# A change to a kernel

A Trainium2 kernel in Tile for eight cores. Each change is traced through the code before it is run; then its result is given, and at the end why.

## The inputs

From the reference program:

~~~python
kernel_name = 'mk_adj_preln_d2_adj_r2_8f6950'
_drawn_inputs = setup_float32
def setup_float32(seed: int=0):
    np.random.seed(seed)
    _w = jnp.asarray
    def _rec_inputs():
        import jax
        import jax.numpy as jnp
        _gk = jax.random.key(0)
        x = -0.0005207 + 1.001 * jax.random.normal(jax.random.fold_in(_gk, 1), (2048, 128), jnp.float32)
        _a = jax.random.bernoulli(jax.random.fold_in(_gk, 2), 0.0078125, (2048, 2048))
        _af = _a.astype(jnp.float32)
        adj = _af
        return (x, adj)
    x, adj = _rec_inputs()
    def _L0_gnn_setup():
        import jax, jax.numpy as jnp
        import numpy as np
        N = 8192
        U = 128
        AVG_DEGREE = 32
        key = jax.random.key(0)
        kx, ka, kw = jax.random.split(key, 3)
        x = jax.random.normal(kx, (N, U), dtype=jnp.float32)
        adj = (jax.random.uniform(ka, (N, N)) < AVG_DEGREE / N).astype(jnp.float32)
        W = jax.random.normal(kw, (U, U), dtype=jnp.float32) * 0.05
        b = jnp.zeros((U,), dtype=jnp.float32)
        return {'x': x, 'adj': adj, 'W': W, 'b': b}
    _L0_gnn_all = _L0_gnn_setup()
    _L0_gnn_in = {k: v for k, v in _L0_gnn_all.items() if k in ('W', 'b')}
    del _L0_gnn_all
    def _L1_gnn_setup():
        import jax, jax.numpy as jnp
        import numpy as np
        N_NODE = 2048
        N_FEA_IN = 128
        N_FEA_OUT = 128
        key = jax.random.key(0)
        k_x, k_a, k_w, k_att = jax.random.split(key, 4)
        stdv_w = 1.0 / np.sqrt(N_FEA_OUT)
        stdv_a = 1.0 / np.sqrt(2 * N_FEA_OUT)
        X = jax.random.normal(k_x, (N_NODE, N_FEA_IN), dtype=jnp.float32)
        A = jax.random.uniform(k_a, (N_NODE, N_NODE), dtype=jnp.float32)
        W = jax.random.uniform(k_w, (N_FEA_IN, N_FEA_OUT), minval=-stdv_w, maxval=stdv_w, dtype=jnp.float32)
        a = jax.random.uniform(k_att, (1, 2 * N_FEA_OUT), minval=-stdv_a, maxval=stdv_a, dtype=jnp.float32)
        return {'X': X, 'A': A, 'W': W, 'a': a}
    _L1_gnn_all = _L1_gnn_setup()
    _L1_gnn_in = {k: v for k, v in _L1_gnn_all.items() if k in ('W', 'a')}
    del _L1_gnn_all
    return {'x': x, 'adj': adj, 'L0_gnn_W': _L0_gnn_in['W'], 'L0_gnn_b': _L0_gnn_in['b'], 'L1_gnn_W': _L1_gnn_in['W'], 'L1_gnn_a': _L1_gnn_in['a']}
def setup_float32(seed=0):
    import zlib
    import numpy as np
    out = dict(_drawn_inputs(seed))
    spreads = {'L0_gnn_b': (0.0, 0.1)}
    factors = {'L1_gnn_a': 6.568}
    for name, (base, spread) in spreads.items():
        noise = np.random.default_rng([zlib.crc32(name.encode()), seed]).standard_normal(out[name].shape)
        drawn = base * np.exp(spread * noise) if base else spread * noise
        out[name] = jnp.asarray(drawn.astype(out[name].dtype))
    for name, factor in factors.items():
        out[name] = (out[name] * factor).astype(out[name].dtype)
    return out
def setup_inputs():
    return {k: jnp.asarray(v).astype(jnp.bfloat16) for k, v in setup_float32(0).items()}
~~~

## The kernel

This version passes the check below.

~~~python
import concourse.bass as bass
from concourse import mybir
from concourse.masks import make_identity
P = 128
R = 8
BF = mybir.dt.bfloat16
F32 = mybir.dt.float32
ACT = mybir.ActivationFunctionType
ALU = mybir.AluOpType
ENG = mybir.EngineType
AX = mybir.AxisListType
G = [list(range(8))]
CORES = ("core_a", "core_b", "hbm")
def input_shard_spec():
    return {"x": (CORES, None), "adj": (CORES, None)}
def kernel(tc, ins, outs):
    nc = tc.nc
    out = outs[0]
    with tc.sbuf_pool(name="main", bufs=1) as pool, tc.psum_pool(name="ps", bufs=1) as psp:
        def sb(shape, dt, name):
            return pool.tile(shape, dt, name=name)
        def rot(shape, dt, tag, bufs, name):
            return pool.tile(shape, dt, tag=tag, bufs=bufs, name=name)
        banks = {"tp": 2, "vy": 2, "num": 4}
        def ps(shape, dt, tag, name):
            return psp.tile(shape, dt, tag=tag, bufs=banks[tag], name=name)
        g1_all = [sb([P, R, P], BF, f"g1_all{a}") for a in range(2)]
        z1_all = [sb([P, R, P], BF, f"z1_all{a}") for a in range(2)]
        e_all = sb([P, R, 2], BF, "e_all")
        s_all = sb([P, R, 4], F32, "s_all")
        ebc_all = sb([P, R, 256], BF, "ebc_all")
        xw_all = sb([P, R, 2, P], BF, "xw_all")
        y0_all = sb([P, R, P], BF, "y0_all")
        y1_all = [sb([P, R, 64], BF, f"y1_all{f}") for f in range(2)]
        o_cuts = [(0, 0, 16), (0, 16, 40), (0, 40, 64), (1, 0, 32), (1, 32, 64)]
        o_all = [sb([hi - lo, R, 2, P], BF, f"o_all{h}_{lo}") for h, lo, hi in o_cuts]
        shared = [*g1_all, *z1_all, e_all, s_all, ebc_all, xw_all, y0_all, *y1_all, *o_all]
        with tc.collective(
            replica_groups=G, shared_outs=[t[:] for t in shared], sems=len(shared)
        ) as cc, tc.manual_schedule(engines={ENG.PE, ENG.DVE, ENG.Activation, ENG.Pool, ENG.SP}):
            sem_of = {id(t): cc.sems[n] for n, t in enumerate(shared)}
            def gather(dst, src, pat, **sizes):
                gather_parts(dst, [(dst[:], src)], pat, **sizes)
            def gather_parts(tile, parts, pat, **sizes):
                sem = sem_of[id(tile)]
                inc = 0
                for dst, src in parts:
                    inc += cc.remote_dma_broadcast_einops(dst, src, remote_sem=sem, repeat=pat, sizes=sizes or None)
                cc.wait_inc(sem, inc, acquire=[tile[:]])
            nc.scalar.preload_act_table_set("silu_and_others")
            x_sb = sb([P, 2, P], BF, "x_sb")
            w0 = sb([P, P], BF, "w0")
            adj_v = ins["adj"][:, :].rearrange("(p a) k -> p a k", a=2)
            adj_sb = sb([P, 2, 2048], BF, "adj_sb")
            def load_adj(eng, c, lo, hi):
                eng.dma_start(out=adj_sb[:, c, lo:hi], in_=adj_v[:, c, lo:hi])
            nc.sync.dma_start(out=x_sb[:], in_=ins["x"][:, :].rearrange("(p a) f -> p a f", a=2))
            load_adj(nc.scalar, 0, 0, 512)
            nc.sync.dma_start(out=w0[:], in_=ins["L0_gnn_W"][:, :])
            load_adj(nc.scalar, 0, 512, 1280)
            load_adj(nc.sync, 0, 1280, 2048)
            load_adj(nc.scalar, 1, 0, 1024)
            load_adj(nc.sync, 1, 1024, 1536)
            load_adj(nc.scalar, 1, 1536, 2048)
            ident = sb([P, P], BF, "ident")
            make_identity(nc, ident[:])
            brow = sb([1, P], BF, "brow")
            nc.gpsimd.dma_start(out=brow[:], in_=ins["L0_gnn_b"][:].unsqueeze(0))
            junk_in = sb([P, 512], BF, "junk_in")
            nc.vector.memset(junk_in[:], 0.0)
            ones_row = sb([1, P], BF, "ones_row")
            nc.vector.memset(ones_row[:], 1.0)
            eps = sb([P, 1], F32, "eps")
            nc.vector.memset(eps[:], 1e-5)
            neg_half = sb([P, 2], F32, "neg_half")
            nc.vector.memset(neg_half[:], -0.5)
            tiny = sb([P, 1], F32, "tiny")
            nc.vector.memset(tiny[:], 1e-12)
            warm_n = [0]
            def warm(n):
                w = ps([P, 512], F32, "num", f"warm{warm_n[0]}")
                warm_n[0] += 1
                for _ in range(n):
                    nc.tensor.matmul(w[:], junk_in[:, :P], junk_in[:], start=True, stop=True)
            warm(6)
            class Norm:
                def __init__(self, src, tag):
                    self.src = src
                    self.st = [sb([P, 6], F32, f"st_{tag}{a}") for a in range(2)]
                    self.mv = sb([P, 2, 2], F32, f"mv_{tag}")
                    self.lv = sb([P, 2], F32, f"lv_{tag}")
                    self.rs = sb([P, 2], F32, f"rs_{tag}")
                    self.u = [sb([P, P], BF, f"u_{tag}{a}") for a in range(2)]
                def stats(self, a):
                    nc.vector.bn_stats(self.st[a][:], self.src[a])
                def aggr(self, a):
                    nc.vector.bn_aggr(self.mv[:, a, :], self.st[a][:])
                def center(self, a):
                    nc.vector.tensor_scalar(self.u[a][:], self.src[a], self.mv[:, a, 0:1], 0.0, ALU.subtract, ALU.max)
            n1 = Norm([x_sb[:, a, :] for a in range(2)], "l0")
            n1.stats(0)
            n1.stats(1)
            n1.aggr(0)
            n1.aggr(1)
            n1.center(0)
            nc.vector.tensor_scalar(n1.lv[:], n1.mv[:, :, 1], 1e-5, None, ALU.add)
            nc.gpsimd.tensor_tensor(n1.rs[:], n1.lv[:], neg_half[:], ALU.pow)
            n1.center(1)
            atq = [sb([P, 4, 2, P], BF, f"at{q}") for q in range(4)]
            at = [atq[n // 2][:, 2 * (n % 2):2 * (n % 2) + 2, :, :] for n in range(8)]
            def at_k(kt):
                return at[kt // 2][:, kt % 2, :, :].rearrange("p c i -> p (c i)")
            def a_transpose(q, c, eng):
                src = adj_sb[:, c, q * 512:(q + 1) * 512].rearrange("i (r p a) -> i r a p", r=2, a=2)
                tp = ps([P, 4, P], BF, "num", f"tp{q}{c}")
                for n in range(4):
                    nc.tensor.transpose(tp[:, n, :], src[:, n // 2, n % 2, :], ident[:])
                if eng is nc.vector:
                    nc.vector.tensor_copy(atq[q][:, :, c, :], tp[:])
                else:
                    nc.scalar.activation(atq[q][:, :, c, :], tp[:], ACT.Copy)
            tph = [ps([P, P], BF, "tp", f"tph{a}") for a in range(2)]
            u1t = [sb([P, P], BF, f"u1t{a}") for a in range(2)]
            gp = [ps([P, P], F32, "vy", f"gp{a}") for a in range(2)]
            g1 = [sb([P, P], BF, f"g1_{a}") for a in range(2)]
            for a in range(2):
                nc.tensor.transpose(tph[a][:], n1.u[a][:], ident[:])
                nc.vector.tensor_copy(u1t[a][:], tph[a][:])
            a_transpose(0, 0, nc.scalar)
            for a in range(2):
                nc.tensor.matmul(gp[a][:], u1t[a][:], w0[:], start=True, stop=True)
            nc.vector.tensor_scalar(g1[0][:], gp[0][:], n1.rs[:, 0:1], None, ALU.mult)
            gather(g1_all[0], g1[0][:], "R p f -> S p R f")
            nc.scalar.activation(g1[1][:], gp[1][:], ACT.Copy, scale=n1.rs[:, 1:2])
            gather(g1_all[1], g1[1][:], "R p f -> S p R f")
            a_transpose(1, 0, nc.scalar)
            w1x = sb([P, P + 2], BF, "w1x")
            nc.vector.memset(w1x[:1, :1], 0.0)
            bcol = sb([P, 1], BF, "bcol")
            nc.vector.memset(bcol[:1, :1], 0.0)
            nc.sync.dma_start(out=bcol[:], in_=ins["L0_gnn_b"][:].unsqueeze(1))
            nc.sync.dma_start(out=w1x[:, :P], in_=ins["L1_gnn_W"][:, :])
            a_bc = sb([P, 2, P], BF, "a_bc")
            nc.sync.dma_start(out=a_bc[:].rearrange("p t f -> p (t f)"), in_=ins["L1_gnn_a"][0, :].partition_broadcast(P))
            for q, c, eng in ((2, 0, nc.vector), (3, 0, nc.scalar), (0, 1, nc.vector), (1, 1, nc.scalar),
                              (2, 1, nc.vector), (3, 1, nc.vector)):
                a_transpose(q, c, eng)
            bf32 = sb([P, 1], F32, "bf32")
            nc.vector.tensor_copy(bf32[:], bcol[:])
            vt = [ps([P, P], F32, "tp", f"vt{c}") for c in range(2)]
            zp = [ps([P, P], F32, "vy", f"zp{c}") for c in range(2)]
            x1t = [sb([P, P], BF, f"x1t{c}") for c in range(2)]
            z1 = [sb([P, P], BF, f"z1_{c}") for c in range(2)]
            def layer1(c, kts):
                for kt in kts:
                    nc.tensor.matmul(vt[c][:], g1_all[kt % 2][:, kt // 2, :], at[kt // 2][:, kt % 2, c, :],
                                     start=kt == 0, stop=kt == 15)
            def project1(c):
                nc.tensor.matmul(zp[c][:], x1t[c][:], w0[:], start=True, stop=True)
                nc.vector.tensor_copy(z1[c][:], zp[c][:])
                gather(z1_all[c], z1[c][:], "R p f -> S p R f")
            layer1(0, range(0, 16, 2))
            layer1(1, range(0, 8, 2))
            layer1(0, range(1, 16, 2))
            nc.scalar.activation(x1t[0][:], vt[0][:], ACT.Silu, bias=bf32[:])
            layer1(1, [8, 10, 12, 14, 1, 3, 5, 7, 9, 11])
            project1(0)
            layer1(1, [13, 15])
            nc.scalar.activation(x1t[1][:], vt[1][:], ACT.Silu, bias=bf32[:])
            project1(1)
            v2 = [ps([P, P], F32, "tp", f"v2_{c}") for c in range(2)]
            for c in range(2):
                nc.tensor.matmul(v2[c][:], ones_row[:], brow[:], start=True, stop=False)
            warm(3)
            wtmp = [sb([P, P], F32, f"wtmp{t}") for t in range(2)]
            wcr = sb([P, 2], F32, "wcr")
            for t in range(2):
                nc.vector.tensor_tensor(wtmp[t][:], w1x[:, :P], a_bc[:, t, :], ALU.mult)
            for t in range(2):
                nc.vector.reduce_sum(wcr[:, t:t + 1], wtmp[t][:], axis=AX.X)
            nc.vector.tensor_copy(w1x[:, P:P + 2], wcr[:])
            for a in range(2):
                for c in range(2):
                    for r in range(R):
                        nc.tensor.matmul(v2[c][:], at[r][:, a, c, :], z1_all[a][:, r, :], start=False,
                                         stop=(a == 1 and r == R - 1))
            x2 = [sb([P, P], F32, f"x2_{a}") for a in range(2)]
            xr = [sb([P, P], F32, f"xr_{a}") for a in range(2)]
            n2 = Norm([t[:] for t in xr], "l1")
            def add_x(a):
                nc.vector.tensor_tensor(xr[a][:], x2[a][:], x_sb[:, a, :], ALU.add)
            for a in range(2):
                nc.scalar.activation(x2[a][:], v2[a][:], ACT.Silu)
            nc.scalar.preload_act_table_set("natural_log_exp_and_others")
            warm(4)
            add_x(0)
            n2.stats(0)
            add_x(1)
            n2.aggr(0)
            n2.stats(1)
            n2.center(0)
            n2.aggr(1)
            n2.center(1)
            nc.scalar.activation(n2.lv[:], n2.mv[:, :, 1], ACT.Ln, bias=eps[:])
            nc.scalar.activation(n2.rs[:], n2.lv[:], ACT.Exp, scale=-0.5)
            rs2, u2 = n2.rs, n2.u
            xres = [sb([P, P], F32, f"xres{h}") for h in range(2)]
            for h, lo, hi in o_cuts:
                for a in range(2):
                    p0 = 2 * lo + a * (hi - lo)
                    nc.sync.dma_start(out=xres[h][p0:p0 + hi - lo, :], in_=xr[a][64 * h + lo:64 * h + hi, :])
            tp2 = [ps([P, P], BF, "tp", f"tp2_{a}") for a in range(2)]
            u2t = [sb([P, P], BF, f"u2t{a}") for a in range(2)]
            sp = ps([P, 2, 2], F32, "num", "sp")
            for a in range(2):
                nc.tensor.transpose(tp2[a][:], u2[a][:], ident[:])
                nc.vector.tensor_copy(u2t[a][:], tp2[a][:])
            for a in range(2):
                nc.tensor.matmul(sp[:, a, :], u2t[a][:], w1x[:, P:P + 2], start=True, stop=True)
            z = sb([P, 2, 2], F32, "z")
            nc.vector.tensor_tensor(z[:], sp[:], rs2[:].unsqueeze(2).to_broadcast([P, 2, 2]), ALU.mult)
            def spread(dst, col):
                nc.tensor.matmul(dst, col.to_broadcast([P, P]), ident[:], start=True, stop=True)
            warm(3)
            e_own = sb([P, 2], BF, "e_own")
            nc.scalar.activation(e_own[:], z[:, :, 0], ACT.Exp, scale=0.99)
            gather(e_all, e_own[:], "R p i -> S p R i")
            s_own = sb([P, 4], F32, "s_own")
            nc.scalar.activation(s_own[:, 0:2], z[:, :, 1], ACT.Exp)
            nc.scalar.activation(s_own[:, 2:4], z[:, :, 1], ACT.Exp, scale=0.01)
            gather(s_all, s_own[:], "R p i -> S p R i")
            sr_own = sb([P, 2], BF, "sr_own")
            nc.scalar.activation(sr_own[:], z[:, :, 1], ACT.Exp, scale=0.99)
            xwp = ps([P, 2, P], F32, "tp", "xwp")
            for a in range(2):
                nc.tensor.matmul(xwp[:, a, :], u2t[a][:], w1x[:, :P], start=True, stop=True)
            xw = sb([P, 2, P], BF, "xw")
            for a in range(2):
                nc.scalar.activation(xw[:, a, :], xwp[:, a, :], ACT.Copy, scale=rs2[:, a:a + 1])
            gather(xw_all, xw[:], "R p a f -> S p R a f")
            warm(2)
            ebc0 = sb([P, 512], BF, "ebc0")
            eb0 = [ps([P, 256], F32, "vy", f"eb0{h}") for h in range(2)]
            eb = ps([P, 512], F32, "tp", "eb")
            for a in range(2):
                spread(eb0[0][:, a * P:a * P + P], e_all[:, 0, a:a + 1])
            for n in range(4):
                spread(eb[:, n * P:n * P + P], e_all[:, n // 2, n % 2:n % 2 + 1])
            nc.scalar.activation(ebc0[:], eb[:], ACT.Copy)
            for a in range(2):
                spread(eb0[1][:, a * P:a * P + P], e_all[:, 1, a:a + 1])
            ep = ps([P, 2, P], F32, "num", "ep")
            for a in range(2):
                spread(ep[:, a, :], e_own[:, a:a + 1])
            ebc_own = sb([P, 2, P], BF, "ebc_own")
            nc.scalar.activation(ebc_own[:], ep[:], ACT.Copy)
            gather(ebc_all, ebc_own[:].rearrange("p a i -> p (a i)"), "R p i -> S p R i")
            rp = ps([P, 2, P], F32, "num", "rp")
            for a in range(2):
                spread(rp[:, a, :], sr_own[:, a:a + 1])
            sr = sb([P, 256], BF, "sr")
            nc.scalar.activation(sr[:], rp[:].rearrange("p a i -> p (a i)"), ACT.Copy)
            ebc = [ebc0[:]] + [ebc_all[:, 2 * c:2 * c + 2, :].rearrange("p r i -> p (r i)") for c in range(1, 4)]
            ath = [sb([P, 2, 2, P], BF, f"ath{n}") for n in range(8)]
            for n in range(8):
                for h, lo, hi in o_cuts:
                    nc.gpsimd.tensor_copy(ath[n][:, :, h, 2 * lo:2 * hi].rearrange("p k (c i) -> p k c i", c=2),
                                          at[n][:, :, :, 64 * h + lo:64 * h + hi])
            dts = [[sb([P, 512], BF, f"d{c}_{k}") for k in range(16)] for c in range(4)]
            def make_d(c, kts):
                for kt in kts:
                    r, a = kt // 2, kt % 2
                    if (c, kt) == (0, 0):
                        pieces = [(dts[c][kt][:, h * 256:h * 256 + 256], eb0[h][:]) for h in range(2)]
                    else:
                        pieces = [(dts[c][kt][:], ebc[c])]
                    for dst, e in pieces:
                        nc.vector.tensor_scalar(dst, e, s_all[:, r, a:a + 1], s_all[:, r, 2 + a:3 + a], ALU.mult, ALU.max)
            e_f32 = sb([P, R, 2], F32, "e_f32")
            dns = {}
            def make_dn(r):
                dns[r] = rot([P, 2, 256], BF, "dn", 3, f"dn{r}")
                for a in range(2):
                    nc.vector.tensor_scalar(dns[r][:, a, :], sr[:], e_f32[:, r, a:a + 1], 1.0, ALU.mult, ALU.max)
            nums = {}
            atts = {}
            def full(r):
                return r, (0, 1), 0, 256
            def half(r, h, js=(0, 1)):
                return r, js, h * P, P
            def num_tile(u):
                r, js, i0, w = u
                nums[u] = ps([P, len(js), w], F32, "num", f"num{r}_{i0}_{js[0]}")
            def num_mm(u, kt):
                r, js, i0, w = u
                for n, a in enumerate(js):
                    j0 = (r % 2) * 256 + a * P
                    nc.tensor.matmul(nums[u][:, n, :], dts[r // 2][kt][:, j0:j0 + P], at_k(kt)[:, i0:i0 + w],
                                     start=(kt == 0 and n == 0), stop=kt == 15, skip_group_check=True)
            def make_rc(u):
                r, js, i0, w = u
                t = f"{len(js)}x{w}"
                lg = rot([P, len(js), w], F32, f"lg{t}", 2, f"lg{r}_{i0}_{js[0]}")
                nc.scalar.activation(lg[:], nums[u][:], ACT.Ln, bias=tiny[:])
                rc = rot([P, len(js), w], BF, f"rc{t}", 3, f"rc{r}_{i0}_{js[0]}")
                nc.scalar.activation(rc[:], lg[:], ACT.Exp, scale=-1.0)
                nums[u] = rc
            def make_att(u):
                r, js, i0, w = u
                atts[u] = rot([P, len(js), w], BF, f"att{len(js)}x{w}", 3, f"att{r}_{i0}_{js[0]}")
                nc.vector.tensor_tensor(atts[u][:], dns[r][:, js[0]:js[-1] + 1, i0:i0 + w], nums[u][:], ALU.mult)
            def y_mm(u):
                r, js, i0, w = u
                for off in range(0, w, P):
                    c2 = (i0 + off) // P
                    for n, a in enumerate(js):
                        nc.tensor.matmul(yps[c2][:], atts[u][:, n, off:off + P], xw_all[:, r, a, :],
                                         start=(r == 0 and a == 0), stop=(r == 7 and a == 1), skip_group_check=True)
            num_tile(full(0))
            num_tile(full(1))
            make_d(0, range(16))
            for kt in range(16):
                for r in range(2):
                    num_mm(full(r), kt)
            deg = sb([P, 8], F32, "deg")
            def degree(q):
                for c in range(2):
                    junk = rot([P, 512], BF, "junk", 2, f"junk{q}{c}")
                    nc.scalar.activation(junk[:], adj_sb[:, c, q * 512:(q + 1) * 512], ACT.Copy, accum_out=deg[:, c * 4 + q:c * 4 + q + 1])
            degree(0)
            degree(1)
            yps = [ps([P, P], F32, "vy", f"yp{c2}") for c2 in range(2)]
            def num_unit(u):
                num_tile(u)
                for kt in range(16):
                    num_mm(u, kt)
            def finish(u):
                make_rc(u)
                make_att(u)
                y_mm(u)
            make_d(1, range(16))
            nc.vector.tensor_copy(e_f32[:], e_all[:])
            num_unit(full(2))
            make_dn(0)
            finish(full(0))
            make_dn(1)
            finish(full(1))
            degree(2)
            make_d(2, range(8))
            num_unit(full(3))
            make_dn(2)
            finish(full(2))
            degree(3)
            make_d(2, range(8, 16))
            num_unit(full(4))
            make_dn(3)
            finish(full(3))
            make_d(3, range(8))
            num_unit(full(5))
            make_dn(4)
            finish(full(4))
            make_d(3, range(8, 16))
            degs = sb([P, 2], F32, "degs")
            nc.vector.reduce_sum(degs[:], deg[:].rearrange("p (c q) -> p c q", c=2), axis=AX.X)
            ysc = sb([P, 2], F32, "ysc")
            nc.vector.scalar_tensor_tensor(ysc[:], degs[:], 0.0, s_own[:, 2:4], ALU.is_gt, ALU.mult)
            num_unit(half(6, 0))
            make_dn(5)
            finish(full(5))
            make_dn(6)
            make_dn(7)
            num_unit(half(7, 0))
            finish(half(6, 0))
            num_unit(half(6, 1))
            finish(half(7, 0))
            y_own = [sb([P, P], BF, f"y_own{a}") for a in range(2)]
            def send_y(c2):
                if c2 == 0:
                    nc.vector.tensor_scalar(y_own[0][:], yps[0][:], ysc[:, 0:1], None, ALU.mult)
                    gather(y0_all, y_own[0][:], "R p f -> S p R f")
                    return
                nc.scalar.activation(y_own[1][:], yps[1][:], ACT.Copy, scale=ysc[:, 1:2])
                for f in range(2):
                    gather(y1_all[f], y_own[1][:, 64 * f:64 * f + 64], "R p f -> S p R f")
            send_y(0)
            last = [half(7, 1, (a,)) for a in range(2)]
            num_unit(last[0])
            num_unit(last[1])
            finish(half(6, 1))
            hp = [ps([P, P], F32, "tp", f"hp{h}") for h in range(2)]
            def at_h(r, a, h):
                return ath[r][:, a, h, :]
            def h_first(h, rs):
                for r in rs:
                    nc.tensor.matmul(hp[h][:], at_h(r, 0, h), y0_all[:, r, :], start=r == 0, stop=False, skip_group_check=True)
            def h_second(h, f, rs=range(R)):
                for r in rs:
                    nc.tensor.matmul(hp[h][:, 64 * f:64 * f + 64], at_h(r, 1, h), y1_all[f][:, r, :], start=False, stop=r == R - 1,
                                     skip_group_check=True)
            finish(last[0])
            h_first(0, range(8))
            h_first(1, range(4))
            finish(last[1])
            send_y(1)
            h_first(1, range(4, 8))
            warm(4)
            o_own = [sb([P, P], BF, f"o_own{h}") for h in range(2)]
            h_second(0, 0)
            h_second(1, 0, range(4))
            h_second(0, 1)
            h_second(1, 0, range(4, 8))
            h_second(1, 1)
            ov = out[:, :].rearrange("(r p a) f -> p r a f", r=R, p=P)
            n = 0
            for h in range(2):
                nc.vector.tensor_tensor(o_own[h][:], hp[h][:], xres[h][:], ALU.add)
                for t, (ch, lo, hi) in zip(o_all, o_cuts):
                    if ch != h:
                        continue
                    gather(t, o_own[h][2 * lo:2 * hi, :], "R (a p) f -> S p R a f", a=2)
                    eng = nc.sync if n % 2 == 0 else nc.scalar
                    n += 1
                    eng.dma_start(out=ov[64 * h + lo:64 * h + hi], in_=t[:])
~~~

## The check

Each version is built for the chip and then run in the instruction-level simulator with its race detector on. The run must end, and the outputs must be finite and agree with the reference within bounds. A version can fail by a data race, a semaphore race, a deadlock, NaN or inf, wrong values, a read of memory that it has not written, or a refusal by the build. The simulator fills memory that was never written with NaN and refuses most reads of bytes that still belong to an earlier tile. Tile gives a tile its slot at its first write; tiles of one tag take their slots in the order in which the code first writes them, while other ready work may be reordered; a deadlock over slots is found when the kernel is built. The race detector takes semaphore waits and drains, with what follows from them, as order. Queue order serves between TensorE's matmuls and transposes, except in the row-tile case below; on another engine it does not order a compute instruction's write after an earlier compute instruction's read, whatever the distance. It also counts as data races, when nothing orders them, two engines on one PSUM bank and 32-partition quadrant, reads included; two matmuls from different row tiles of one tiling mode into one bank and quadrant; and two Pool instructions in which different Q7 cores both read or both write the same 16 partitions, the cores being counted from each operand's start partition. A wait on an engine's compute instruction covers its earlier compute instructions. Most reads of SBUF or PSUM bytes last written under another tensor's name are refused, padding included.

## Change 1, to the kernel above

~~~diff
--- before.py
+++ after.py
@@ -31,10 +31,11 @@
         ebc_all = sb([P, R, 256], BF, "ebc_all")
         xw_all = sb([P, R, 2, P], BF, "xw_all")
         y0_all = sb([P, R, P], BF, "y0_all")
-        y1_all = [sb([P, R, 64], BF, f"y1_all{f}") for f in range(2)]
+        y1_all = sb([64, R, P], BF, "y1_all")
+        y2_all = [sb([P, R, 64], BF, f"y2_all{f}") for f in range(2)]
         o_cuts = [(0, 0, 16), (0, 16, 40), (0, 40, 64), (1, 0, 32), (1, 32, 64)]
         o_all = [sb([hi - lo, R, 2, P], BF, f"o_all{h}_{lo}") for h, lo, hi in o_cuts]
-        shared = [*g1_all, *z1_all, e_all, s_all, ebc_all, xw_all, y0_all, *y1_all, *o_all]
+        shared = [*g1_all, *z1_all, e_all, s_all, ebc_all, xw_all, y0_all, y1_all, *y2_all, *o_all]
         with tc.collective(
             replica_groups=G, shared_outs=[t[:] for t in shared], sems=len(shared)
         ) as cc, tc.manual_schedule(engines={ENG.PE, ENG.DVE, ENG.Activation, ENG.Pool, ENG.SP}):
@@ -286,8 +287,8 @@
             atts = {}
             def full(r):
                 return r, (0, 1), 0, 256
-            def half(r, h, js=(0, 1)):
-                return r, js, h * P, P
+            def part(r, h, js=(0, 1)):
+                return r, js, (0, 192)[h], (192, 64)[h]
             def num_tile(u):
                 r, js, i0, w = u
                 nums[u] = ps([P, len(js), w], F32, "num", f"num{r}_{i0}_{js[0]}")
@@ -311,10 +312,11 @@
                 nc.vector.tensor_tensor(atts[u][:], dns[r][:, js[0]:js[-1] + 1, i0:i0 + w], nums[u][:], ALU.mult)
             def y_mm(u):
                 r, js, i0, w = u
-                for off in range(0, w, P):
-                    c2 = (i0 + off) // P
+                for lo in range(i0, i0 + w, P) if i0 % P == 0 else (i0,):
+                    hi = min(i0 + w, (lo // P + 1) * P)
+                    c2, p0 = divmod(lo, P)
                     for n, a in enumerate(js):
-                        nc.tensor.matmul(yps[c2][:], atts[u][:, n, off:off + P], xw_all[:, r, a, :],
+                        nc.tensor.matmul(yps[c2][p0:p0 + hi - lo, :], atts[u][:, n, lo - i0:hi - i0], xw_all[:, r, a, :],
                                          start=(r == 0 and a == 0), stop=(r == 7 and a == 1), skip_group_check=True)
             num_tile(full(0))
             num_tile(full(1))
@@ -356,7 +358,7 @@
             make_dn(3)
             finish(full(3))
             make_d(3, range(8))
-            num_unit(full(5))
+            num_unit(part(5, 0))
             make_dn(4)
             finish(full(4))
             make_d(3, range(8, 16))
@@ -364,46 +366,51 @@
             nc.vector.reduce_sum(degs[:], deg[:].rearrange("p (c q) -> p c q", c=2), axis=AX.X)
             ysc = sb([P, 2], F32, "ysc")
             nc.vector.scalar_tensor_tensor(ysc[:], degs[:], 0.0, s_own[:, 2:4], ALU.is_gt, ALU.mult)
-            num_unit(half(6, 0))
+            num_unit(part(6, 0))
             make_dn(5)
-            finish(full(5))
+            finish(part(5, 0))
             make_dn(6)
             make_dn(7)
-            num_unit(half(7, 0))
-            finish(half(6, 0))
-            num_unit(half(6, 1))
-            finish(half(7, 0))
+            num_unit(part(7, 0))
+            finish(part(6, 0))
+            num_unit(part(5, 1))
+            num_unit(part(6, 1))
+            finish(part(7, 0))
             y_own = [sb([P, P], BF, f"y_own{a}") for a in range(2)]
-            def send_y(c2):
-                if c2 == 0:
-                    nc.vector.tensor_scalar(y_own[0][:], yps[0][:], ysc[:, 0:1], None, ALU.mult)
-                    gather(y0_all, y_own[0][:], "R p f -> S p R f")
-                    return
-                nc.scalar.activation(y_own[1][:], yps[1][:], ACT.Copy, scale=ysc[:, 1:2])
-                for f in range(2):
-                    gather(y1_all[f], y_own[1][:, 64 * f:64 * f + 64], "R p f -> S p R f")
-            send_y(0)
-            last = [half(7, 1, (a,)) for a in range(2)]
+            nc.vector.tensor_scalar(y_own[0][:], yps[0][:], ysc[:, 0:1], None, ALU.mult)
+            gather(y0_all, y_own[0][:], "R p f -> S p R f")
+            nc.vector.tensor_scalar(y_own[1][:64, :], yps[1][:64, :], ysc[:64, 1:2], None, ALU.mult)
+            gather(y1_all, y_own[1][:64, :], "R p f -> S p R f")
+            make_rc(part(5, 1))
+            make_att(part(5, 1))
+            last = [part(7, 1, (a,)) for a in range(2)]
             num_unit(last[0])
+            y_mm(part(5, 1))
             num_unit(last[1])
-            finish(half(6, 1))
+            finish(part(6, 1))
             hp = [ps([P, P], F32, "tp", f"hp{h}") for h in range(2)]
             def at_h(r, a, h):
                 return ath[r][:, a, h, :]
+            def h_mm(h, r, lhs, rhs, f0=0, f1=P, **flags):
+                nc.tensor.matmul(hp[h][:, f0:f1], lhs, rhs, skip_group_check=True, **flags)
             def h_first(h, rs):
                 for r in rs:
-                    nc.tensor.matmul(hp[h][:], at_h(r, 0, h), y0_all[:, r, :], start=r == 0, stop=False, skip_group_check=True)
+                    h_mm(h, r, at_h(r, 0, h), y0_all[:, r, :], start=r == 0, stop=False)
+            def h_mid(h, rs):
+                for r in rs:
+                    h_mm(h, r, at_h(r, 1, h)[:64], y1_all[:, r, :], start=False, stop=False)
             def h_second(h, f, rs=range(R)):
                 for r in rs:
-                    nc.tensor.matmul(hp[h][:, 64 * f:64 * f + 64], at_h(r, 1, h), y1_all[f][:, r, :], start=False, stop=r == R - 1,
-                                     skip_group_check=True)
+                    h_mm(h, r, at_h(r, 1, h)[64:], y2_all[f][64:, r, :], 64 * f, 64 * f + 64, start=False, stop=r == R - 1)
             finish(last[0])
             h_first(0, range(8))
-            h_first(1, range(4))
+            h_first(1, range(8))
             finish(last[1])
-            send_y(1)
-            h_first(1, range(4, 8))
-            warm(4)
+            nc.scalar.activation(y_own[1][64:, :], yps[1][64:, :], ACT.Copy, scale=ysc[64:, 1:2])
+            for f in range(2):
+                gather_parts(y2_all[f], [(y2_all[f][64:], y_own[1][64:, 64 * f:64 * f + 64])], "R p f -> S p R f")
+            h_mid(0, range(8))
+            h_mid(1, range(8))
             o_own = [sb([P, P], BF, f"o_own{h}") for h in range(2)]
             h_second(0, 0)
             h_second(1, 0, range(4))
~~~

### Trace

1. The hunks, in order.
   - Shared tiles: `y1_all` becomes one [64, 8, 128] tile, and two `y2_all[f]` [128, 8, 64] tiles are added. `sems=len(shared)` grows by one.
   - `half` becomes `part`: pieces of 192 and 64 columns instead of 128 and 128. The tags become `lg/rc/att2x192`, `2x64` and `1x64`.
   - `y_mm` cuts at multiples of 128 and writes `yps[c2][p0:p0 + hi - lo, :]`.
   - `full(5)` is split. Its second part is run later, with `make_rc`, `make_att` and `y_mm` apart.
   - `send_y` is replaced by three scalings (DVE, DVE, ACT) and three kinds of gather.
   - `h_mid` is new. `h_second` takes partitions 64 to 127. `warm(4)` goes, and `h_first(1)` runs whole before `finish(last[1])`.

2. Shared tiles: does each semaphore still match its tile? `sem_of` is built by enumerating `shared`, and the list holds `y1_all, *y2_all`, so each tile has its own index. Growth is 2 KiB per partition for `y2_all`, less small changes in the tags, which is small.

3. `part` in `num_mm`. `part(5, 0)` = (5, (0,1), 0, 192); its PSUM tile is 2 × 192 × 4 = 1536 bytes, within one 2 KiB bank. `part(5, 1)` = (5, (0,1), 192, 64), 512 bytes. `start` is set only at kt 0, n 0. It clears the bank's bits, so n 1 finds clear bits and overwrites, then adds. `at_k(kt)[:, 192:256]` stays inside 256 columns. Values are right.

4. Are four `num` banks enough with `part(5, 1)` inserted? Around it, `finish(part(6, 0))` has emptied 6_0, so the live tiles are 7_0, 5_1 and 6_1: three. `finish(part(7, 0))` and `make_rc(part(5, 1))` then empty two before `last[0]` and `last[1]`, giving 6_1 plus two. No cycle.

5. Does `dn` with 3 slots hold `dn5` long enough? `dn5`, `dn6` and `dn7` are the last three written. They take the slots of `dn2`, `dn3` and `dn4`, whose readers `finish(full(2))` to `finish(full(4))` are earlier in the code. Nothing later claims `dn5`, and `make_att(part(5, 1))` reads it intact. `att2x192` has three users in three slots; `att2x64` has two users. The suspicion closes.

6. `y_mm` by hand. `full(0)`: lo 0 and 128, each hi − lo = 128, `start=True` at a = 0 on 128 partitions of each bank. `part(5, 0)`: lo 0 gives `yps[0][0:128]`; lo 128, hi 192 gives `yps[1][0:64]` with `atts[:, n, 128:192]`. `part(5, 1)`: i0 % 128 = 64, so the loop is `(192,)`, hi 256, giving `yps[1][64:128]` from columns 0 to 64. `last[a]` is the same at r = 7, with stop at a = 1. All contractions span 128 partitions, so one row tile is used; only the column tile varies. Sums are complete: the lower half of `yps[1]` ends with `part(7, 0)`, the upper half with `last[1]`.

7. Can the DVE read of `yps[1][:64, :]` meet PE writing `yps[1][64:, :]`? The read covers quadrants 0 and 1, the writes quadrants 2 and 3. The Trainium skill's PSUM page says different quadrants of one bank may be accessed together. Its lower-half writes are an ordinary dependency of the read. Closes.

8. The gathers. `y_own[1][:64, :]` into `y1_all` has 64 partitions on both sides. `gather_parts` for `y2_all[f]` writes only `[64:]`, and the acquire names the whole tile; the only readers use `y2_all[f][64:, r, :]`. Partitions 0 to 63 are never read. No unwritten read shows.

9. Operands of the last product. `h_mid` multiplies `at_h(r, 1, h)[:64]` by `y1_all[:, r, :]`: K = 64, start partition 0 on both sides. `h_second` uses `at_h(r, 1, h)[64:]` and `y2_all[f][64:, r, :]`: K = 64, start partition 64 on both. Legal. The numbers agree: rows 0 to 63 plus rows 64 to 127 make the old K = 128 sum, and `h_first` carries the only `start`.

10. The row tiles of these two. By the Trainium skill's TensorE page the row tile follows from where the operands start in SBUF. `h_mid` sits at row 0 and `h_second` at row 64, both of 64 rows: two row tiles of one tiling mode. Both write all 128 partitions of `hp[h]`, and a `tp` tile is one bank. `h_mid(0, ...)` writes columns 0 to 128 of `hp[0]`; `h_second(0, 0)` writes columns 0 to 64 of it. Same bank, all four quadrants, same bytes.

11. Is there an order between them other than the PE queue? The PE order is `h_mid(0)` r 0..7, `h_mid(1)` r 0..7, then `h_second(0, 0)` r 0..7. The waits before `h_second(0, 0)` concern `y2_all[0]`. That gather depends on the ACT scaling of `yps[1][64:, :]`, which depends on `finish(last[1])`, emitted before `h_mid`. So the arrival of `y2_all` implies nothing about `h_mid` having completed. No other engine reads `hp` until the final `tensor_tensor`, so no wait returns to PE through it. The eight `h_mid(1)` matmuls are queue distance only, and they write the other bank.

12. Does Tile add a semaphore for the pair? Two TensorE instructions get queue order only, and the case excepted is precisely two row tiles of one tiling mode into one bank. The check says queue order does not serve across row tiles of one tiling mode. For `h_mid(1)` and `h_second(1, 0)` the same holds, with even the eight `h_second(0, 0)` matmuls between giving no wait. `h_first` uses 128 rows, another mode, so it is not this pair.

13. The rest. The removed `warm(4)` held no data. The ACT scaling at partitions 64 to 127 reads PSUM, scale and output from the same start. `xres`, `o_own` and the output gathers are untouched.

14. Weighing. Slots, sums, shapes and gathers all close. The row-tile pair on `hp[h]` is unordered on every schedule, since no semaphore path exists. The forecast is a data race reported at the first `h_second` matmuls into a bank that `h_mid` has written.

Verdict before the run: it fails with a data race (chance of passing: 8 in 100).

### Result

The version failed with a data race.

~~~text
concourse.bass_interp.WorkerRaceCondition: Worker process crashed during simulation: 1 (exit code 1), 2 (exit code 1), 4 (exit code 1), 5 (exit code 1), 7 (exit code 1), 8 (exit code 1)
Worker 1 raised bass_rust.PsumBankConflict: PSUM bank conflict (core 0): PE WRITE(hp0_1152) and the earlier PE WRITE(hp0_1152) both use PSUM bank 4, partitions 0-31, and nothing orders them: the earlier instruction is PE instruction #1108 and engine PE is only synchronized with PE instructions through #1092. PSUM collision: two Tensor Engine matmuls from different row tiles (stationary operands at SBUF partitions 0 and 64, tiling mode 64x128) write the same PSUM bank quadrant (partitions 0-127 and 0-127) without ordering. The PE array runs different row tiles of one tiling mode concurrently; o [cut]
Prior Instruction I-1196 :  PE Matmult out=[dt.float32@hp0_1152_set:[[128, 128], [1, 128]]] in=[dt.bfloat16@y1_all_109_set+896:[[1024, 64], [1, 128]], dt.bfloat16@ath7_465_set+256:[[512, 64], [1, 128]]] start_tensor_calc=False stop_tensor_calc=False tile_size=(64, 128) tile_position=(0, 0) ldweights=False  layer=timed_kernel
Current Instruction I-1207 :  PE Matmult wait:S[DMAHOSTGEN3_88]>=48 out=[dt.float32@hp0_1152_set:[[128, 128], [1, 64]]] in=[dt.bfloat16@y2_all0_110_set+32768:[[512, 64], [1, 64]], dt.bfloat16@ath0_458_set+33024:[[512, 64], [1, 128]]] start_tensor_calc=False stop_tensor_calc=False tile_size=(64, 128) tile_position=(64, 0) ldweights=False  layer=timed_kernel
Prior Instruction Traceback:
File "kernel.py", line 412, in kernel
h_mid(0, range(8))
File "kernel.py", line 401, in h_mid
h_mm(h, r, at_h(r, 1, h)[:64], y1_all[:, r, :], start=False, stop=False)
File "kernel.py", line 395, in h_mm
nc.tensor.matmul(hp[h][:, f0:f1], lhs, rhs, skip_group_check=True, **flags)
~~~

## Trying a fix

Steps 10 to 12 found it: I-1196 is the last `h_mid(0)` matmul at row 0, I-1207 the first of `h_second(0, 0)` at row 64, both on `hp0_1152`, bank 4. PE is synchronized only through #1092, before #1108. The two row tiles need separate banks, for both values of `h`.

~~~diff
--- before.py
+++ after.py
@@ -390,4 +390,5 @@
             finish(part(6, 1))
             hp = [ps([P, P], F32, "tp", f"hp{h}") for h in range(2)]
+            hm = [ps([P, P], F32, "num", f"hm{h}") for h in range(2)]
             def at_h(r, a, h):
                 return ath[r][:, a, h, :]
@@ -399,5 +400,5 @@
             def h_mid(h, rs):
                 for r in rs:
-                    h_mm(h, r, at_h(r, 1, h)[:64], y1_all[:, r, :], start=False, stop=False)
+                    nc.tensor.matmul(hm[h][:], at_h(r, 1, h)[:64], y1_all[:, r, :], start=r == 0, stop=r == R - 1)
             def h_second(h, f, rs=range(R)):
                 for r in rs:
@@ -412,4 +413,6 @@
             h_mid(0, range(8))
             h_mid(1, range(8))
+            for h in range(2):
+                nc.vector.tensor_tensor(xres[h][:], hm[h][:], xres[h][:], ALU.add)
             o_own = [sb([P, P], BF, f"o_own{h}") for h in range(2)]
             h_second(0, 0)
~~~

Row-0 products now fill `hm[h]` in `num` banks, while `hp[h]` keeps `h_first` and `h_second`. DVE folds `hm[h]` into `xres[h]`, so each addition has one PSUM input and SBUF does not grow. Every earlier `num` tile has its `Ln` read earlier in the code, so two of four slots are available. `start=r == 0` opens the new sums. What remains is a hidden fault in the partial-partition gathers or the output part. Chance of passing: 87 in 100.

The patched version passed the check.

The pass confirms that separate banks for the two row tiles end the reported race, which was on `hp[0]`, and no race is left on `hp[1]`; the patched version was not run on a chip. The patch cures the fault and keeps the split. It gives up direct accumulation of the lower rows into `hp[h]`, taking two `num` banks and two DVE additions. Banks of their own for `h_second` would also separate them. "The two row tiles need separate banks" is too strict, since an order other than the PE queue between them would serve as well. "Every earlier `num` tile has its `Ln` read" is false: `warm`, `tp{q}{c}`, `sp`, `ep` and `rp` tiles have none.

## Why change 1 failed

The deciding rule, that PE queue order does not hold between row tiles of one tiling mode that write one bank and quadrant, is in the check, the message and the Trainium skill's PSUM page. The chip raises the collision where the two overlap in time: that page reports error 1004 at four or more columns per matmul, and these write 64 or 128.

In the passing kernel `h_second` contracted all 128 partitions, like `h_first`, so `hp[h]` never met a second row tile.

The trace in hindsight. Steps 10 to 12 decided it, and the message confirms them for `h` = 0. Step 2 is wrong about the growth: the `lg`, `rc` and `att` tags do not take away from it but add 3840 bytes per partition (7680 before, 11520 after), more than the 2 KiB of `y2_all`. Nothing failed by it, since both versions were built. Step 4's two counts, three live `num` tiles each time, are right. That step 7's doubt about `yps[1]` closes is supported for the simulator: the patched version keeps that read and those writes. The slot and `dn` doubts of steps 4 and 5 are settled by the same pass, for the simulator. So are the gathers of step 8, since the patched version leaves those into `y1_all` and `y2_all` as they were.

To carry over. When a change splits a matmul's contraction into partition ranges that accumulate into one PSUM tile, compare the SBUF start partitions of the pieces: different row tiles of one tiling mode need an order other than the PE queue, or banks of their own.
